# A change to a kernel

A Trainium2 kernel in raw Bass. Each change is traced through the code before it is run; then its result is given, and at the end why.

## The inputs

From the reference program:

~~~python
kernel_name = 'mk_metaformer_d1_conv_nchw128_r2_27ddea'
_drawn_inputs = setup_inputs
def setup_inputs(seed: int=0):
    np.random.seed(seed)
    _w = jnp.asarray
    def _rec_inputs():
        import jax
        import jax.numpy as jnp
        _gk = jax.random.key(seed)
        x = -7.109e-05 + 0.9999 * jax.random.normal(jax.random.fold_in(_gk, 1), (8, 64, 128, 128), jnp.float32)
        return x
    x = _rec_inputs()
    def _L0_conv_setup():
        import jax, jax.numpy as jnp
        import numpy as np
        C = 64
        GROUPS = 8
        EPS = 1e-05
        key = jax.random.key(seed)
        ks = jax.random.split(key, 7)
        x = jax.random.normal(ks[0], (8, C, 128, 128), dtype=jnp.float32)
        gn_w = jax.random.normal(ks[1], (C,), dtype=jnp.float32) * 0.02 + 1.0
        gn_b = jax.random.normal(ks[2], (C,), dtype=jnp.float32) * 0.02
        w1 = jax.random.normal(ks[3], (C, C), dtype=jnp.float32) * (1.0 / np.sqrt(C))
        b1 = jax.random.normal(ks[4], (C,), dtype=jnp.float32) * 0.02
        w2 = jax.random.normal(ks[5], (C, C), dtype=jnp.float32) * (1.0 / np.sqrt(C))
        b2 = jax.random.normal(ks[6], (C,), dtype=jnp.float32) * 0.02
        return {'x': x, 'gn_w': gn_w, 'gn_b': gn_b, 'w1': w1, 'b1': b1, 'w2': w2, 'b2': b2}
    _L0_conv_all = _L0_conv_setup()
    _L0_conv_in = {k: v for k, v in _L0_conv_all.items() if k in ('gn_w', 'gn_b', 'w1', 'b1', 'w2', 'b2')}
    del _L0_conv_all
    def _L0_ffn_setup():
        import jax, jax.numpy as jnp
        import numpy as np
        B, S, D, E, H, O, K = (256, 1024, 64, 32, 256, 64, 8)
        key = jax.random.key(seed)
        k0, k1, k2, k3 = jax.random.split(key, 4)
        x = jax.random.normal(k0, (B, S, D), dtype=jnp.float32)
        gate_w = jax.random.normal(k1, (E, D), dtype=jnp.float32) * (1.0 / np.sqrt(D))
        gate_b = jnp.zeros((E,), dtype=jnp.float32)
        weight1 = jax.random.uniform(k2, (E, D + 1, H), dtype=jnp.float32, minval=-1.0, maxval=1.0) * (1.0 / np.sqrt(D + 1))
        weight2 = jax.random.uniform(k3, (E, H + 1, O), dtype=jnp.float32, minval=-1.0, maxval=1.0) * (1.0 / np.sqrt(H + 1))
        return {'x': x, 'gate_w': gate_w, 'gate_b': gate_b, 'weight1': weight1, 'weight2': weight2}
    _L0_ffn_all = _L0_ffn_setup()
    _L0_ffn_in = {k: v for k, v in _L0_ffn_all.items() if k in ('gate_w', 'gate_b', 'weight1', 'weight2')}
    del _L0_ffn_all
    return {'x': x, 'L0_conv_gn_w': _L0_conv_in['gn_w'], 'L0_conv_gn_b': _L0_conv_in['gn_b'], 'L0_conv_w1': _L0_conv_in['w1'], 'L0_conv_b1': _L0_conv_in['b1'], 'L0_conv_w2': _L0_conv_in['w2'], 'L0_conv_b2': _L0_conv_in['b2'], 'L0_ffn_gate_w': _L0_ffn_in['gate_w'], 'L0_ffn_gate_b': _L0_ffn_in['gate_b'], 'L0_ffn_weight1': _L0_ffn_in['weight1'], 'L0_ffn_weight2': _L0_ffn_in['weight2']}
def setup_inputs(seed=0):
    import zlib
    import numpy as np
    out = dict(_drawn_inputs(seed))
    spreads = {'L0_ffn_gate_b': (0.0, 0.8)}
    factors = {'L0_conv_gn_w': 7.238,
     'L0_conv_gn_b': 8.0,
     'L0_conv_b1': 21.524,
     'L0_conv_b2': 5.331,
     'L0_ffn_gate_w': 8.0,
     'L0_ffn_weight1': 8.0,
     'L0_ffn_weight2': 8.0}
    for name, (base, spread) in spreads.items():
        noise = np.random.default_rng([zlib.crc32(name.encode()), seed]).standard_normal(out[name].shape)
        drawn = base * np.exp(spread * noise) if base else spread * noise
        out[name] = jnp.asarray(drawn.astype(out[name].dtype))
    for name, factor in factors.items():
        out[name] = (out[name] * factor).astype(out[name].dtype)
    return out
~~~

## The kernel

This version passes the check below. Parts that the changes do not touch are left out, as marked.

~~~python
from contextlib import ExitStack
import concourse.bass as bass
from concourse import mybir
F32 = mybir.dt.float32
F32R = mybir.dt.float32r
U32 = mybir.dt.uint32
ALU = mybir.AluOpType
ACT = mybir.ActivationFunctionType
AX = mybir.AxisListType
P = 128
C = 64
HALVES = 2
NB = 8
PIX = 128 * 128
HW = PIX // HALVES
CH = 512
SUB = 256
NCH = HW // CH
GRP = 4
NG = NCH // GRP
NE = 32
K = 8
HID = 256
EPS_C = 1e-6
EPS = 1e-5
GN_GROUP = 8
GATHERS = K * NE // P
ORDER = (0, 1, 5, 2, 3, 6, 4, 7)
SCATTERS = ((0, 0), (1, 0), (0, 1), (1, 1), (5, 0), (2, 0), (5, 1), (2, 1),
            (3, 0), (6, 0), (3, 1), (6, 1), (4, 0), (7, 0), (4, 1), (7, 1))
LOOPED = 5
PIECES = 4
PIECE = HW // 2 // PIECES
CAND = PIECES * K
MRG = 2 * CAND + PIECES
STEPS = NCH + 1
L_AT = {1: (0, 1), 2: (2, 3), 3: (4, 5), 8: (6, 7)}
C_AT = {s: tuple(range(GRP * (s - 4), GRP * (s - 3))) for s in range(4, 8)}
S_AT = {9: (0, 1), 10: (2, 3, 4, 5), 11: (6, 7, 8, 9), 12: (10, 11, 12, 13), 13: (14, 15)}
ADD_AT = {10: (0, 1), 11: (2, 3), 12: (4, 5), 13: (6, 7), 14: (8,), 15: (9,), 16: (10, 11)}
LATE_ADD_AT = {0: 12, 1: 13, 2: 14, 3: 15}
MAX_AT, FIND_AT, EXP_AT = {1: 0, 4: 1, 6: 2, 8: 3}, {1: 0, 5: 1, 7: 2, 9: 3}, {2: 0, 6: 1, 8: 2, 10: 3}
SUMX_AT = {0: (0, 1), 1: (2,), 2: (3,)}
PAIR_AT, NORM_AT = (10, 12, 14), (8, 9, 10)
MEAN_AT, RSTD_AT, GN_AT, MERGE_AT = 3, 8, 13, 11
NL, NSPREAD = 2 * PIECES, 2 * NCH
def place(b):
    return (b % 2, b // 2) if b < LOOPED else (b - LOOPED + 2, 0)
def spreads(s, p1, tl):
    def of(t):
        return ([("L", k) for k in L_AT.get(t, ())] if tl else []) + \
               ([("C", k) for k in C_AT.get(t, ())] + [("S", k) for k in S_AT.get(t, ())] if p1 else [])
    return of(s), sum(len(of(t)) for t in range(s))
def spread_pairs(it):
    if isinstance(it, int):
        return ((it + 1) * NSPREAD if it < 1 else
                2 * NSPREAD + (NL + NSPREAD) * min(it - 1, 6) + NL * max(it - 7, 0)) // 2
    return NSPREAD + (NL + NSPREAD) // 2 * (it - 1)
def chunk_of(s):
    return GRP * (s % GRP) + s // GRP
def spread_at(it, kind, k, p1, tl):
    every = [job for s in range(STEPS) for job in spreads(s, p1, tl)[0]]
    i = every.index((kind, k))
    return i % 2, spread_pairs(it) + i // 2 + 1
def mk_metaformer_kernel(nc, x, gn_w, gn_b, w1T, b1, w2T, b2, gateT, gate_b, e_w1, e_w2, *outs):
    ctx = ExitStack()
    with ctx:
        def sb(name, shape, dt=F32):
            return ctx.enter_context(nc.sbuf_tensor(name, shape, dt))
        def bank(name):
            return ctx.enter_context(nc.psum_tensor(name, [P, CH], F32))
        def sem(name):
            return ctx.enter_context(nc.semaphore(name))
# ... lines 74 to 77 left out
        tok = [sb(f"tok{i}", [P, HALVES, GRP, C]) for i in range(2)]
# ... lines 79 to 84 left out
        second = sb("second", [P, 1])
# ... lines 86 to 107 left out
        gs = sb("gs", [P, 2])
        gt = sb("gt", [P, 12])
        b1n = sb("b1n", [P, 2])
        spare = sb("spare", [P, 1])
        cnd = sb("cnd", [P, MRG])
        top_i = sb("top_i", [P, K], U32)
        top_hi = sb("top_hi", [P, K], U32)
# ... lines 115 to 127 left out
        pv = sb("pv", [NE, 2 * K])
        pvm = sb("pvm", [P, 2 * GATHERS, 4])
        pvt = sb("pvt", [P, 2 * GATHERS])
        offs = sb("offs", [P, 1])
        idxf = sb("idxf", [P, GATHERS])
        idx_all = sb("idx_all", [P, NB, GATHERS], U32)
        px_all = sb("px_all", [P, NB, GATHERS])
        tv_all = sb("tv_all", [P, NB, GATHERS])
        tr = sb("tr", [P, 6, NB * GATHERS])
        def batches(ap):
            return ap.rearrange("p (b g c) -> p b g c", b=NB, g=GATHERS)
        sqc_f = sqc[:].rearrange("p g n -> p (g n)")
        rows_all = batches(sqc_f[:, 0:NB * GATHERS * C])
# ... lines 141 to 164 left out
        w_in, x_in = sem("w_in"), [sem(f"x_in{m}") for m in range(NG)]
# ... lines 166 to 176 left out
        stored = [sem(f"stored{i}") for i in range(2)]
# ... lines 178 to 180 left out
        tval_done, pv_ready, rep_done, idx_ready = (sem(n) for n in ("tval_done", "pv_ready", "rep_done", "idx_ready"))
        rows_in = [sem("rows_in0"), sem("rows_in1")]
        scattered = [sem(f"scattered{i}") for i in range(len(outs))]
        late_ready, zero_ready, ht_ready = sem("late_ready"), sem("zero_ready"), sem("ht_ready")
        t2_done = sem("t2_done")
        ln_steps, rvar_ready, rln_done, ry_ready = (sem(n) for n in ("ln_steps", "rvar_ready", "rln_done", "ry_ready"))
        z_ready, pool_done, pooled_ready = (sem(n) for n in ("z_ready", "pool_done", "pooled_ready"))
        ew_in, l1_done, gelu_done, l2_done = (sem(n) for n in ("ew_in", "l1_done", "gelu_done", "l2_done"))
        eo_ready, ob_done, diag_ready = (sem(n) for n in ("eo_ready", "ob_done", "diag_ready"))
        pxr_done, eq_ready, z_done, add_done, row_ready = (
            sem(n) for n in ("pxr_done", "eq_ready", "z_done", "add_done", "row_ready"))
        pex_done, ebias_ready = sem("pex_done"), sem("ebias_ready")
        pool_steps, const_steps = sem("pool_steps"), sem("const_steps")
        x_h = x.rearrange("b c (h k m n) -> b h c k m n", h=HALVES, k=GRP, m=NG)
        out_ts = [o.rearrange("b (h j p t) c -> b j p h (t c)", h=HALVES, j=NCH, p=P) for o in outs]
        out_rows = [o.rearrange("b p c -> (b p) c") for o in outs]
        MEAN_STEPS, RSTD_STEPS, GN_STEPS, TAIL_STEPS = 1, 4, 7, 38
        def chunk(buf, s):
            j = chunk_of(s)
            return buf[:, CH * j:CH * (j + 1)]
        def piece(buf, i):
            return buf[:, PIECE * i:PIECE * (i + 1)]
        def used(eng, it, kind, k, p1, tl):
            bank, count = spread_at(it, kind, k, p1, tl)
            eng.wait_ge(bc_used[bank], count)
        def first(jobs):
            return len(jobs) // 2 if len(jobs) >= 4 else 0
        def wait(eng, s, value):
            if not isinstance(value, int) or value > 0:
                eng.wait_ge(s, value)
        def hold(eng, cell):
            eng.tensor_tensor(cell, second[:, 0:1], second[:, 0:1], ALU.mult)
        class Steps:
            def __init__(self, eng, s, base):
                self.eng, self.sem, self.base, self.n = eng, s, base, 0
            def __call__(self, ins):
                self.n += 1
                ins.then_inc(self.sem, 1)
                self.eng.wait_ge(self.sem, self.base + self.n)
        def newton(link, v, y, a, eps):
            link(nc.vector.scalar_tensor_tensor(out=a, in0=v, scalar=eps, in1=y, op0=ALU.add, op1=ALU.mult))
            link(nc.vector.scalar_tensor_tensor(out=a, in0=a, scalar=-0.5, in1=y, op0=ALU.mult, op1=ALU.mult))
        block = ctx.enter_context(nc.Block())
        @block.sync
        def _(sp):
            def load(b, m, slot):
                for h in range(HALVES):
                    dst = xs[slot][C * h:C * h + C, :].rearrange("c (k m n) -> c k m n", k=GRP, m=NG)[:, :, m, :]
                    src = x_h[b, h, :, :, m, :] if isinstance(b, int) else \
                        x_h[bass.ds(b, 1), h, :, :, m, :].rearrange("a c k n -> (a c) k n")
                    sp.dma_start(dst, src).then_inc(x_in[m], 16)
            for m in range(NG):
                load(0, m, 0)
            for vec, src in enumerate((gn_w, gn_b, b1, b2)):
                for h in range(HALVES):
                    sp.dma_start(vecs[C * h:C * h + C, vec:vec + 1], src.rearrange("(c a) -> c a", a=1)).then_inc(w_in, 16)
            sp.dma_start(gate_bias[:], gate_b.rearrange("(e a) -> e a", a=1)).then_inc(w_in, 16)
            sp.wait_ge(const_d, 1)
            for h in range(HALVES):
                r = slice(C * h, C * h + C)
                sp.dma_start(w1bd[r, r], w1T).then_inc(w_in, 16)
                sp.dma_start(w2bd[r, r], w2T).then_inc(w_in, 16)
                sp.dma_start(gbd[r, NE * h:NE * h + NE], gateT).then_inc(w_in, 16)
            sp.wait_ge(sumx_done, 1)
            for m in range(NG):
                load(1, m, 1)
            def load_weights(part):
                e = slice(NE // 4 * part, NE // 4 * (part + 1))
                if part == 0:
                    sp.wait_ge(grp_done, 7 * NG)
                    sp.dma_start(eb2, e_w2[:, HID, :]).then_inc(ew_in, 16)
                sp.dma_start(ew1[:, e], e_w1[e].rearrange("e d n -> d e n")).then_inc(ew_in, 16)
                for k in range(2):
                    sp.dma_start(ew2[:, e, k, :], e_w2[e, k * P:(k + 1) * P, :].rearrange("e p o -> p e o")).then_inc(ew_in, 16)
            def iteration(it, par, loads, i=None):
                for s in range(NCH + 1):
                    if isinstance(it, int) and it == NB - 1 and s in (2, 5, 8, 11):
                        load_weights((s - 2) // 3)
                    if s < NCH:
                        sp.wait_ge(tok_done, it * NCH + s + 1)
                        if isinstance(it, int):
                            q, at = place(it)
                            dst = out_ts[q][at, chunk_of(s)]
                        else:
                            dst = out_ts[par][bass.ds(i + 1 - par, 1), chunk_of(s)].rearrange("a p h n -> (a p) h n")
                        sp.dma_start(dst, tok[s % 2][:].rearrange("p h t c -> p h (t c)")).then_inc(stored[s % 2], 16)
                    if loads and (s > GRP and s % GRP == 1 or s == NCH):
                        m = NG - 1 if s == NCH else s // GRP - 1
                        sp.wait_ge(grp_done, it * NG + m + 1)
                        load(it + 2, m, par)
            iteration(0, 0, True)
            with sp.Fori(0, 2) as i:
                iteration(2 * i + 1, 1, True, i)
                iteration(2 * i + 2, 0, True, i)
            iteration(5, 1, True)
            iteration(6, 0, False)
            iteration(7, 1, False)
        @block.tensor
        def _(pe):
            def sub_sum(dst, src, s, sub, start):
                c, q = s % GRP, 2 * (s // GRP) + sub
                col = CH * chunk_of(s) if src.shape[-1] == HW else CH * (s % GRP)
                return pe.matmul(dst[32 * c:32 * c + 32], stat_w[:, q, :], src[:, col + SUB * sub:col + SUB * sub + SUB],
                                 start=start, stop=True, skip_group_check=True)
            def sum_group(dst, src, m, first):
                for sub in range(2):
                    for c in range(GRP):
                        mm = sub_sum(dst, src, GRP * m + c, sub, first and m == 0 and sub == 0)
                return mm
            def spread_chunk(dst, stat, j):
                c = j // GRP
                for sub in range(2):
                    w = 2 * C * (2 * (j % GRP) + sub)
                    mm = pe.matmul(dst[:, SUB * sub:SUB * sub + SUB], spread[32 * c:32 * c + 32, w:w + 2 * C],
                                   stat[32 * c:32 * c + 32, :], start=True, stop=True)
                return mm
            def iteration(it, par, p1, p2, tl):
# ... lines 298 to 319 left out
                def conv1(b, par, s):
                    if s == 0:
                        pe.wait_ge(w1n_ready, 2 * b + 1)
                    wait(pe, h_done, NCH * b + s)
                    pe.matmul(pc[:], w1n[par][:], chunk(us[par], s), start=True, stop=True).then_inc(c_done, 1)
                def conv2(s):
                    pe.wait_ge(h_done, NCH * b + s + 1)
                    wait(pe, x1_done, NCH * b + s)
                    pe.matmul(pd[:], w2bd[:], hid[s % 2][:], start=True, stop=True).then_inc(d_done, 1)
                def logits_and_tokens(s):
                    pe.wait_ge(x1_done, NCH * b + s + 1)
                    wait(pe, lcopy_done, NCH * b + s)
                    col = CH * chunk_of(s)
                    for slot in range(2):
                        mm = pe.matmul(lgp[C * slot:C * slot + C], gcen[:],
                                       xs[par][:, col + SUB * slot:col + SUB * slot + SUB], start=True, stop=True)
                    mm.then_inc(e_done, 1)
                    wait(pe, tok_done, NCH * b + s)
                    for k in range(4):
                        mm = pe.transpose(pt[:, P * k:P * k + P], xs[par][:, col + k:col + CH:4], ident[:])
                    mm.then_inc(t_done, 1)
                for s in range(STEPS):
# ... lines 342 to 399 left out
                    if p1 and s in SUMX_AT:
                        if s == 0:
                            wait(pe, w1n_ready, 2 * n)
                            if tl:
                                pe.wait_ge(idx_ready, t + 1)
                        for m in SUMX_AT[s]:
                            pe.wait_ge(x_in[m], 32 * (n + 1))
                            mm = sum_group(st1[:, 0:SUB], xs[nxt][:], m, True)
                        if m == NG - 1:
                            mm.then_inc(sumx_done, 1)
            def pool_rows(b0, b1):
                for b in range(b0, b1):
                    for g in range(GATHERS):
                        mm = pe.matmul(pc[0:C, NE * b:NE * b + NE], zs[:, b, g, :], esel[:],
                                       start=(g == 0), stop=(g == GATHERS - 1))
                mm.then_inc(pool_done, 1)
            def spread_pixels(p):
                pe.wait_ge(diag_ready, p + 1)
                wait(pe, eq_ready, p - 1)
                pe.matmul(bc[p % 2][:], ones[:], diags[p], start=True, stop=True).then_inc(pxr_done, 1)
# ... lines 420 to 422 left out
            pe.matmul(pe_b[:, 0:C], cen[:], gbd[:], start=True, stop=True).then_inc(const_t, 1)
            pe.wait_ge(const_v, 3)
            iteration(0, 0, True, True, False)
            with pe.Fori(0, 3) as i:
                iteration(2 * i + 1, 1, True, True, True)
                iteration(2 * i + 2, 0, True, True, True)
            iteration(7, 1, False, True, True)
            iteration(8, 0, False, False, True)
            spread_pixels(3)
# ... lines 432 to 457 left out
            def expert_rows(half):
                for i, b in enumerate(ORDER[4 * half:4 * half + 4]):
                    mm = pe.matmul((pe_b, pd)[half][:, C * i:C * i + C], eot[:, P * b:P * b + P], id2[:], start=True, stop=True)
                mm.then_inc(ob_done, 1)
            def add_rows(i):
                b = ORDER[i]
                pe.wait_ge(z_done, i + 1)
                wait(pe, row_ready, i - 1)
                for g in range(GATHERS):
                    col = GATHERS * C * (i // 2) + C * g
                    for f in range(GATHERS):
                        mm = pe.matmul(add_banks[i % 2][:, col:col + C], eq[:, b, f, P * g:P * g + P], zc[:, b, f, :],
                                       start=(f == 0), stop=(f == GATHERS - 1))
                mm.then_inc(add_done, 1)
# ... lines 472 to 478 left out
        def _(act):
            def rsqrt_start(v, ln, y, eps, ln_done, y_ready, count):
                nc.scalar.activation(ln, v, ACT.Ln, bias=eps).then_inc(ln_done, 1)
                act.wait_ge(ln_done, count)
                nc.scalar.activation(y, ln, ACT.Exp, scale=-0.5).then_inc(y_ready, 1)
            def token_rsqrt(part, b0, b1):
                act.wait_ge(rvar_ready, part + 1)
                n = slice(GATHERS * b0, GATHERS * b1)
                rsqrt_start(tr[:, 1, n], tr[:, 3, n], tr[:, 2, n], 0.0, rln_done, ry_ready, part + 1)
# ... lines 488 to 490 left out
                def relu(b, par, s):
                    act.wait_ge(c_done, NCH * b + s + 1)
                    wait(act, d_done, NCH * b + s - 1)
                    if s == 0:
                        act.wait_ge(w1n_ready, 2 * (b + 1))
                    nc.scalar.activation(hid[s % 2][:], pc[:], ACT.Relu, bias=b1n[:, par:par + 1]).then_inc(h_done, 1)
                def square_xc(k):
                    used(act, it, "C", k, p1, tl)
                    wait(act, sumsq_done, NG * n + k // GRP)
                    nc.scalar.activation(sqc[:, k % GRP, :], chunk(us[nxt], k), ACT.Square).then_inc(sqc_done, 1)
                def square_u(k):
                    used(act, it, "S", k, p1, tl)
                    wait(act, usq_done, NCH * n + k - 1)
                    if k == 0:
                        wait(act, gnred_ready, 2 * n)
                    nc.scalar.activation(junk[:, k % 2, :], chunk(us[nxt], k), ACT.Square,
                                         accum_out=gsq[:, k:k + 1]).then_inc(usq_done, 1)
# ... lines 508 to 550 left out
            nc.scalar.preload_act_table_set("natural_log_exp_and_others")
            iteration(-1, 1, True, False, False)
            iteration(0, 0, True, True, False)
            with act.Fori(0, 3) as i:
                iteration(2 * i + 1, 1, True, True, True)
                iteration(2 * i + 2, 0, True, True, True)
            iteration(7, 1, False, True, True)
            iteration(8, 0, False, False, True)
            token_rsqrt(1, 6, NB)
# ... lines 560 to 564 left out
        def _(dve):
            def iteration(it, par, p1, p2, tl):
# ... lines 567 to 569 left out
                def pix(i):
                    return cnd[:, CAND + K * i:CAND + K * (i + 1)]
# ... lines 572 to 586 left out
                for s in range(STEPS):
# ... lines 588 to 636 left out
                    if tl and s in MAX_AT:
                        i = MAX_AT[s]
                        for k in (2 * i, 2 * i + 1):
                            used(dve, it, "L", k, p1, tl)
                        hold(dve, spare[:, 0:1])
                        tail(nc.vector.max(cnd[:, K * i:K * i + K], piece(lg[nxt], i)))
                    if tl and s in FIND_AT:
                        i = FIND_AT[s]
                        hold(dve, spare[:, 0:1])
                        tail(nc.vector.max_index(top_i[:], cnd[:, K * i:K * i + K], piece(lg[nxt], i)))
                        nc.vector.tensor_scalar(nmax[:, i:i + 1], cnd[:, K * i:K * i + 1], -1.0, None, ALU.mult)
                        tail(nc.vector.tensor_scalar(top_hi[:], top_i[:], 0xFFFFFF00, None, ALU.bitwise_and))
                        tail(nc.vector.scalar_tensor_tensor(out=pix(i), in0=top_i[:], scalar=rowoff[:], in1=top_hi[:],
                                                            op0=ALU.add, op1=ALU.add))
                        nc.vector.tensor_scalar(pix(i), pix(i), float(2 * PIECE * i), None, ALU.add).then_inc(top_ready, 1)
                    if p2 and not p1 and s == 0:
                        nc.vector.tensor_copy(idx_all[:, LOOPED:LOOPED + 1, :], px_all[:, LOOPED:LOOPED + 1, :]).then_inc(late_ready, 1)
                    if p2 and not p1 and s == 2:
                        nc.vector.memset(ones[:], 1.0)
                    if tl and s == MERGE_AT + 1:
                        dve.wait_ge(mrg_done, t + 1)
                        m4 = mrg_p.rearrange("e (r k) -> e r k", r=4)
                        nc.vector.tensor_copy(cpix[:].rearrange("e (r k) -> e r k", r=4), m4[:, :, CAND:2 * CAND])
                        nc.vector.tensor_copy(csum[:].rearrange("e (r k) -> e r k", r=4), m4[:, :, 2 * CAND:])
                        tail(nc.vector.tensor_copy(cval[:].rearrange("e (r k) -> e r k", r=4), m4[:, :, 0:CAND]))
                        hold(dve, spare[:, 0:1])
                        tail(nc.vector.max(fval[:], cval[:]))
                        hold(dve, spare[:, 0:1])
                        tail(nc.vector.max_index(fpos[:], fval[:], cval[:]))
                        tail(nc.vector.tensor_tensor(gbm[:, 0:1], fval[:, 0:1], gate_bias[:], ALU.add))
                        nc.vector.tensor_tensor(gbm[:, 1:2], gate_bias[:], gbm[:, 0:1], ALU.subtract).then_inc(bias_ready, 1)
                        tail(nc.vector.tensor_copy(fposf[:], fpos[:]))
                    def pixels(half):
                        ks = slice(K // 2 * half, K // 2 * (half + 1))
                        onehot = onehots[p1]
                        shape = [NE, K // 2, 4 * CAND]
                        tail(nc.vector.tensor_tensor(onehot, iota[:].unsqueeze(1).broadcast_to(shape),
                                                     fposf[:, ks].unsqueeze(2).broadcast_to(shape), ALU.is_equal))
                        tail(nc.vector.tensor_tensor(onehot, onehot, cpix[:].unsqueeze(1).broadcast_to(shape), ALU.mult))
                        tail(nc.vector.tensor_reduce(pv[:, ks], onehot, AX.X, ALU.add))
# ... lines 677 to 712 left out
                    if tl and s == STEPS - 1:
                        dve.wait_ge(rep_done, t + 1)
                        tail(nc.vector.tensor_tensor(pvm[:], kmask[:].unsqueeze(1).broadcast_to([P, 2 * GATHERS, 4]),
                                                     rep_p.rearrange("p (a k) -> p a k", k=4), ALU.mult))
                        tail(nc.vector.tensor_reduce(pvt[:], pvm[:], AX.X, ALU.add))
                        tail(nc.vector.tensor_scalar(idxf[:], pvt[:, 0:GATHERS], 0.0 if isinstance(it, int) else offs[:],
                                                     None, ALU.add))
                        at = slice(t, t + 1) if isinstance(t, int) else bass.ds(t, 1)
                        nc.vector.tensor_copy(idx_all[:, at, :], idxf[:].unsqueeze(1))
                        nc.vector.tensor_copy(px_all[:, at, :], pvt[:, 0:GATHERS].unsqueeze(1))
                        tail(nc.vector.tensor_copy(tv_all[:, at, :], pvt[:, GATHERS:].unsqueeze(1)))
                        nc.vector.tensor_scalar(offs[:], offs[:], float(PIX * (1 - par)), None, ALU.add).then_inc(idx_ready, 1)
                        assert tail.n == TAIL_STEPS, tail.n
            lns = Steps(dve, ln_steps, 0)
            def token_norm(part, b0, b1, stages=(0, 1, 2)):
                n0, n1 = GATHERS * b0, GATHERS * b1
                shape = [P, n1 - n0, C]
                r = rows_all.rearrange("p b g c -> p (b g) c")[:, n0:n1]
                zz = zs.rearrange("p b g c -> p (b g) c")[:, n0:n1]
                q = zsq[part][:, 0:(n1 - n0) * C].rearrange("p (n c) -> p n c", c=C)
                mean, var, y, a, rs, ws = (tr[:, i, n0:n1] for i in range(6))
                if 0 in stages:
                    dve.wait_ge(rows_in[part], 16 * GATHERS * (b1 - b0))
                    lns(nc.vector.tensor_reduce(mean, r, AX.X, ALU.add))
                    lns(nc.vector.tensor_scalar(mean, mean, 1.0 / C, None, ALU.mult))
                    lns(nc.vector.tensor_tensor(zz, r, mean.unsqueeze(2).broadcast_to(shape), ALU.subtract))
                if 1 in stages:
                    lns(nc.vector.tensor_tensor(q, zz, zz, ALU.mult))
                    lns(nc.vector.tensor_reduce(var, q, AX.X, ALU.add))
                    nc.vector.tensor_scalar(var, var, 1.0 / C, EPS, ALU.mult, ALU.add).then_inc(rvar_ready, 1)
                if 2 in stages:
                    dve.wait_ge(ry_ready, part + 1)
                    newton(lns, var, y, a, 0.0)
                    lns(nc.vector.scalar_tensor_tensor(out=rs, in0=a, scalar=1.5, in1=y, op0=ALU.add, op1=ALU.mult))
                    lns(nc.vector.tensor_tensor(ws, rs, tv_all[:, b0:b1].rearrange("p b g -> p (b g)"), ALU.mult))
                    nc.vector.tensor_tensor(zz, zz, ws.unsqueeze(2).broadcast_to(shape), ALU.mult).then_inc(z_ready, 1)
            def diagonals(p):
                pairs = px_all[:, 2 * p:2 * p + 2, :].rearrange("p b g -> p (b g)")
                shape = [P, 2 * GATHERS, P]
                nc.vector.tensor_tensor(diags[p].rearrange("p (n i) -> p n i", i=P), ident[:].unsqueeze(1).broadcast_to(shape),
                                        pairs.unsqueeze(2).broadcast_to(shape), ALU.mult).then_inc(diag_ready, 1)
            def equal_pixels(p):
                dve.wait_ge(pxr_done, p + 1)
                for i, b in enumerate((2 * p, 2 * p + 1)):
                    for f in range(GATHERS):
                        ins = nc.vector.tensor_scalar(eq[:, b, f, :], bc[p % 2][:, SUB * i:SUB * i + SUB],
                                                      px_all[:, b, f:f + 1], None, ALU.is_equal)
                ins.then_inc(eq_ready, 1)
                dve.wait_ge(eq_ready, p + 1)
# ... lines 762 to 764 left out
            nc.vector.memset(gbd[:], 0.0).then_inc(const_d, 1)
            for r in range(4):
                nc.vector.memset(rowoff[32 * r:32 * r + 32, :], float(SUB * (r // 2) + HW * (r % 2)))
            nc.vector.memset(offs[:], 0.0).then_inc(idx_ready, 1)
            nc.vector.memset(gt[:, 10:11], EPS_C)
            cv(nc.vector.memset(stat_w[:], 0.0))
            sw = stat_w[:].rearrange("p q m -> p (q m)")
# ... lines 772 to 794 left out
            dve.wait_ge(const_t, 1)
            nc.vector.tensor_copy(gcen[:], pe_b[:, 0:C]).then_inc(const_v, 1)
            iteration(0, 0, True, True, False)
            with dve.Fori(0, 3) as i:
                iteration(2 * i + 1, 1, True, True, True)
                iteration(2 * i + 2, 0, True, True, True)
            iteration(7, 1, False, True, True)
            iteration(8, 0, False, False, True)
            diagonals(3)
# ... lines 804 to 824 left out
            def contributions(half):
                dve.wait_ge(ob_done, half + 1)
                shape = [P, GATHERS, C]
                for i, b in enumerate(ORDER[4 * half:4 * half + 4]):
                    nc.vector.tensor_tensor(zc[:, b], (pe_b, pd)[half][:, C * i:C * i + C].unsqueeze(1).broadcast_to(shape),
                                            tv_all[:, b].unsqueeze(2).broadcast_to(shape), ALU.mult).then_inc(z_done, 1)
            def result_rows(i):
                dve.wait_ge(add_done, i + 1)
                rv = rows_all[:, ORDER[i]].rearrange("p g c -> p (g c)")
                col = GATHERS * C * (i // 2)
                nc.vector.tensor_tensor(rv, rv, add_banks[i % 2][:, col:col + GATHERS * C], ALU.add).then_inc(row_ready, 1)
# ... lines 836 to 841 left out
        def _(pool):
# ... lines 843 to 855 left out
                                              channel_multiplier=-1)
            ins.then_inc(const_p, 1)
            def gather(b):
                last = max(b, LOOPED - 1)
                for q in range(2):
                    pool.wait_ge(stored[q], 16 * (NCH // 2) * (last + 1))
                pool.wait_ge(idx_ready, last + 2)
                pool.wait_ge(late_ready, 1)
                for g in range(GATHERS):
                    nc.gpsimd.indirect_dma_start(
                        rows_all[:, b, g, :], None, out_rows[place(b)[0]],
                        bass.IndirectOffsetOnAxis(ap=idx_all[:, b, g:g + 1], axis=0)).then_inc(rows_in[b >= 6], 16)
            def iteration(it, par, p1, p2, tl):
                b, n, t = it, it + 1, it - 1
                nxt = 1 - par
                for s in range(STEPS):
                    if p2 and not p1 and 1 <= s <= 6:
                        gather(s - 1)
                    if not p1 and not p2 and s == 0:
                        pool.wait_ge(idx_ready, NB)
                        pool.wait_ge(h_done, NCH * NB)
                        nc.gpsimd.memset(pool_f, 1.0)
                        nc.gpsimd.memset(eot, 0.0).then_inc(zero_ready, 1)
                    if p2 and s in LATE_ADD_AT:
                        k = LATE_ADD_AT[s]
                        pool.wait_ge(w1n_ready, 2 * (b + 1))
                        nc.gpsimd.tensor_tensor(chunk(xs[par], k), chunk(xs[par], k), chunk(us[par], k),
                                                ALU.add).then_inc(s_done, 1)
                    if p2 and s < NCH:
                        pool.wait_ge(x1_done, NCH * b + s + 1)
                        wait(pool, grp_done, NG * b + s // GRP)
                        xc = chunk(xs[par], s)
                        nc.gpsimd.tensor_tensor(sqx[:, s % GRP, :], xc, xc, ALU.mult).then_inc(sqx_done, 1)
                    if p1:
                        for k in ADD_AT.get(s, ()):
                            used(pool, it, "S", k, p1, tl)
                            nc.gpsimd.tensor_tensor(chunk(xs[nxt], k), chunk(xs[nxt], k), chunk(us[nxt], k),
                                                    ALU.add).then_inc(s_done, 1)
            pool.wait_ge(const_p, 2)
            iteration(-1, 1, True, False, False)
            iteration(0, 0, True, True, False)
            with pool.Fori(0, 3) as i:
                iteration(2 * i + 1, 1, True, True, True)
                iteration(2 * i + 2, 0, True, True, True)
            iteration(7, 1, False, True, True)
            iteration(8, 0, False, False, True)
            gather(6)
            gather(7)
            before = [0] * len(outs)
            for b, g in SCATTERS:
                pool.wait_ge(row_ready, ORDER.index(b) + 1)
                q = place(b)[0]
                wait(pool, scattered[q], 16 * before[q])
                nc.gpsimd.indirect_dma_start(
                    out_rows[q], bass.IndirectOffsetOnAxis(ap=idx_all[:, b, g:g + 1], axis=0),
                    rows_all[:, b, g, :], None).then_inc(scattered[q], 16)
                before[q] += 1
            for q in range(len(outs)):
                pool.wait_ge(scattered[q], 16 * before[q])
def kernel(x, L0_conv_gn_w, L0_conv_gn_b, L0_conv_w1, L0_conv_b1, L0_conv_w2, L0_conv_b2,
           L0_ffn_gate_w, L0_ffn_gate_b, L0_ffn_weight1, L0_ffn_weight2):
    import numpy as np
    import concourse.bacc as bacc
    from concourse.bass_utils import run_bass_kernel_spmd
    ins = {
        "x": np.ascontiguousarray(x).reshape(NB, C, PIX),
        "gn_w": L0_conv_gn_w, "gn_b": L0_conv_gn_b,
        "w1T": np.asarray(L0_conv_w1).T, "b1": L0_conv_b1,
        "w2T": np.asarray(L0_conv_w2).T, "b2": L0_conv_b2,
        "gateT": np.asarray(L0_ffn_gate_w).T, "gate_b": L0_ffn_gate_b,
        "e_w1": L0_ffn_weight1, "e_w2": L0_ffn_weight2,
    }
    nc = bacc.Bacc("TRN2", target_bir_lowering=False, num_devices=1)
    arrays, args = {}, []
    for name, a in ins.items():
        a = np.ascontiguousarray(a)
        arrays[f"in_{name}"] = a
        args.append(nc.dram_tensor(f"in_{name}", a.shape, mybir.dt.from_np(a.dtype), kind="ExternalInput").ap())
    places = [place(b) for b in range(NB)]
    names = [f"out_rows{q}" for q in range(max(q for q, _ in places) + 1)]
    for q, name in enumerate(names):
        count = sum(p[0] == q for p in places)
        args.append(nc.dram_tensor(name, (count, PIX, C), F32, kind="ExternalOutput").ap())
    mk_metaformer_kernel(nc, *args)
    r = run_bass_kernel_spmd(nc, [arrays], core_ids=[0])
    got = np.stack([r.results[0][names[q]][at] for q, at in places])
    return np.ascontiguousarray(got.transpose(0, 2, 1)).reshape(NB, C, 128, 128)
~~~

## The check

Each version is built for the chip and then run in the instruction-level simulator with its race detector on. The run must end, and the outputs must be finite and agree with the reference within bounds. A version can fail by a data race, a semaphore race, a deadlock, NaN or inf, wrong values, a read of memory that it has not written, or a refusal by the build. The simulator fills memory that was never written with NaN and refuses most reads of bytes that still belong to an earlier tile. The race detector takes semaphore waits and drains, with what follows from them, as order. Queue order serves between TensorE's matmuls and transposes, except in the row-tile case below; on another engine it does not order a compute instruction's write after an earlier compute instruction's read, whatever the distance. It also counts as data races, when nothing orders them, two engines on one PSUM bank and 32-partition quadrant, reads included; two matmuls from different row tiles of one tiling mode into one bank and quadrant; and two Pool instructions in which different Q7 cores both read or both write the same 16 partitions, the cores being counted from each operand's start partition. A wait on an engine's compute instruction covers its earlier compute instructions. Most reads of SBUF or PSUM bytes last written under another tensor's name are refused, padding included.

## Change 1, to the kernel above

~~~diff
--- before.py
+++ after.py
@@ -28,7 +28,6 @@
 ORDER = (0, 1, 5, 2, 3, 6, 4, 7)
 SCATTERS = ((0, 0), (1, 0), (0, 1), (1, 1), (5, 0), (2, 0), (5, 1), (2, 1),
             (3, 0), (6, 0), (3, 1), (6, 1), (4, 0), (7, 0), (4, 1), (7, 1))
-LOOPED = 5
 PIECES = 4
 PIECE = HW // 2 // PIECES
 CAND = PIECES * K
@@ -44,18 +43,14 @@
 PAIR_AT, NORM_AT = (10, 12, 14), (8, 9, 10)
 MEAN_AT, RSTD_AT, GN_AT, MERGE_AT = 3, 8, 13, 11
 NL, NSPREAD = 2 * PIECES, 2 * NCH
-def place(b):
-    return (b % 2, b // 2) if b < LOOPED else (b - LOOPED + 2, 0)
 def spreads(s, p1, tl):
     def of(t):
         return ([("L", k) for k in L_AT.get(t, ())] if tl else []) + \
                ([("C", k) for k in C_AT.get(t, ())] + [("S", k) for k in S_AT.get(t, ())] if p1 else [])
     return of(s), sum(len(of(t)) for t in range(s))
 def spread_pairs(it):
-    if isinstance(it, int):
-        return ((it + 1) * NSPREAD if it < 1 else
-                2 * NSPREAD + (NL + NSPREAD) * min(it - 1, 6) + NL * max(it - 7, 0)) // 2
-    return NSPREAD + (NL + NSPREAD) // 2 * (it - 1)
+    return ((it + 1) * NSPREAD if it < 1 else
+            2 * NSPREAD + (NL + NSPREAD) * min(it - 1, 6) + NL * max(it - 7, 0)) // 2
 def chunk_of(s):
     return GRP * (s % GRP) + s // GRP
 def spread_at(it, kind, k, p1, tl):
@@ -108,7 +103,6 @@
         gs = sb("gs", [P, 2])
         gt = sb("gt", [P, 12])
         b1n = sb("b1n", [P, 2])
-        spare = sb("spare", [P, 1])
         cnd = sb("cnd", [P, MRG])
         top_i = sb("top_i", [P, K], U32)
         top_hi = sb("top_hi", [P, K], U32)
@@ -128,8 +122,6 @@
         pv = sb("pv", [NE, 2 * K])
         pvm = sb("pvm", [P, 2 * GATHERS, 4])
         pvt = sb("pvt", [P, 2 * GATHERS])
-        offs = sb("offs", [P, 1])
-        idxf = sb("idxf", [P, GATHERS])
         idx_all = sb("idx_all", [P, NB, GATHERS], U32)
         px_all = sb("px_all", [P, NB, GATHERS])
         tv_all = sb("tv_all", [P, NB, GATHERS])
@@ -181,7 +173,7 @@
         tval_done, pv_ready, rep_done, idx_ready = (sem(n) for n in ("tval_done", "pv_ready", "rep_done", "idx_ready"))
         rows_in = [sem("rows_in0"), sem("rows_in1")]
         scattered = [sem(f"scattered{i}") for i in range(len(outs))]
-        late_ready, zero_ready, ht_ready = sem("late_ready"), sem("zero_ready"), sem("ht_ready")
+        zero_ready, ht_ready = sem("zero_ready"), sem("ht_ready")
         t2_done = sem("t2_done")
         ln_steps, rvar_ready, rln_done, ry_ready = (sem(n) for n in ("ln_steps", "rvar_ready", "rln_done", "ry_ready"))
         z_ready, pool_done, pooled_ready = (sem(n) for n in ("z_ready", "pool_done", "pooled_ready"))
@@ -192,9 +184,8 @@
         pex_done, ebias_ready = sem("pex_done"), sem("ebias_ready")
         pool_steps, const_steps = sem("pool_steps"), sem("const_steps")
         x_h = x.rearrange("b c (h k m n) -> b h c k m n", h=HALVES, k=GRP, m=NG)
-        out_ts = [o.rearrange("b (h j p t) c -> b j p h (t c)", h=HALVES, j=NCH, p=P) for o in outs]
-        out_rows = [o.rearrange("b p c -> (b p) c") for o in outs]
-        MEAN_STEPS, RSTD_STEPS, GN_STEPS, TAIL_STEPS = 1, 4, 7, 38
+        out_ts = [o.rearrange("(h j p t) c -> j p h (t c)", h=HALVES, j=NCH, p=P) for o in outs]
+        MEAN_STEPS, RSTD_STEPS, GN_STEPS, TAIL_STEPS = 1, 4, 7, 36
         def chunk(buf, s):
             j = chunk_of(s)
             return buf[:, CH * j:CH * (j + 1)]
@@ -206,10 +197,8 @@
         def first(jobs):
             return len(jobs) // 2 if len(jobs) >= 4 else 0
         def wait(eng, s, value):
-            if not isinstance(value, int) or value > 0:
+            if value > 0:
                 eng.wait_ge(s, value)
-        def hold(eng, cell):
-            eng.tensor_tensor(cell, second[:, 0:1], second[:, 0:1], ALU.mult)
         class Steps:
             def __init__(self, eng, s, base):
                 self.eng, self.sem, self.base, self.n = eng, s, base, 0
@@ -226,9 +215,7 @@
             def load(b, m, slot):
                 for h in range(HALVES):
                     dst = xs[slot][C * h:C * h + C, :].rearrange("c (k m n) -> c k m n", k=GRP, m=NG)[:, :, m, :]
-                    src = x_h[b, h, :, :, m, :] if isinstance(b, int) else \
-                        x_h[bass.ds(b, 1), h, :, :, m, :].rearrange("a c k n -> (a c) k n")
-                    sp.dma_start(dst, src).then_inc(x_in[m], 16)
+                    sp.dma_start(dst, x_h[b, h, :, :, m, :]).then_inc(x_in[m], 16)
             for m in range(NG):
                 load(0, m, 0)
             for vec, src in enumerate((gn_w, gn_b, b1, b2)):
@@ -252,29 +239,19 @@
                 sp.dma_start(ew1[:, e], e_w1[e].rearrange("e d n -> d e n")).then_inc(ew_in, 16)
                 for k in range(2):
                     sp.dma_start(ew2[:, e, k, :], e_w2[e, k * P:(k + 1) * P, :].rearrange("e p o -> p e o")).then_inc(ew_in, 16)
-            def iteration(it, par, loads, i=None):
+            def iteration(it, par, loads):
                 for s in range(NCH + 1):
-                    if isinstance(it, int) and it == NB - 1 and s in (2, 5, 8, 11):
+                    if it == NB - 1 and s in (2, 5, 8, 11):
                         load_weights((s - 2) // 3)
                     if s < NCH:
                         sp.wait_ge(tok_done, it * NCH + s + 1)
-                        if isinstance(it, int):
-                            q, at = place(it)
-                            dst = out_ts[q][at, chunk_of(s)]
-                        else:
-                            dst = out_ts[par][bass.ds(i + 1 - par, 1), chunk_of(s)].rearrange("a p h n -> (a p) h n")
-                        sp.dma_start(dst, tok[s % 2][:].rearrange("p h t c -> p h (t c)")).then_inc(stored[s % 2], 16)
+                        sp.dma_start(out_ts[it][chunk_of(s)], tok[s % 2][:].rearrange("p h t c -> p h (t c)")).then_inc(stored[s % 2], 16)
                     if loads and (s > GRP and s % GRP == 1 or s == NCH):
                         m = NG - 1 if s == NCH else s // GRP - 1
                         sp.wait_ge(grp_done, it * NG + m + 1)
                         load(it + 2, m, par)
-            iteration(0, 0, True)
-            with sp.Fori(0, 2) as i:
-                iteration(2 * i + 1, 1, True, i)
-                iteration(2 * i + 2, 0, True, i)
-            iteration(5, 1, True)
-            iteration(6, 0, False)
-            iteration(7, 1, False)
+            for it in range(NB):
+                iteration(it, it % 2, it + 2 < NB)
         @block.tensor
         def _(pe):
             def sub_sum(dst, src, s, sub, start):
@@ -401,7 +378,7 @@
                         if s == 0:
                             wait(pe, w1n_ready, 2 * n)
                             if tl:
-                                pe.wait_ge(idx_ready, t + 1)
+                                wait(pe, idx_ready, t)
                         for m in SUMX_AT[s]:
                             pe.wait_ge(x_in[m], 32 * (n + 1))
                             mm = sum_group(st1[:, 0:SUB], xs[nxt][:], m, True)
@@ -423,9 +400,8 @@
             pe.matmul(pe_b[:, 0:C], cen[:], gbd[:], start=True, stop=True).then_inc(const_t, 1)
             pe.wait_ge(const_v, 3)
             iteration(0, 0, True, True, False)
-            with pe.Fori(0, 3) as i:
-                iteration(2 * i + 1, 1, True, True, True)
-                iteration(2 * i + 2, 0, True, True, True)
+            for it in range(1, NB - 1):
+                iteration(it, it % 2, True, True, True)
             iteration(7, 1, False, True, True)
             iteration(8, 0, False, False, True)
             spread_pixels(3)
@@ -551,9 +527,8 @@
             nc.scalar.preload_act_table_set("natural_log_exp_and_others")
             iteration(-1, 1, True, False, False)
             iteration(0, 0, True, True, False)
-            with act.Fori(0, 3) as i:
-                iteration(2 * i + 1, 1, True, True, True)
-                iteration(2 * i + 2, 0, True, True, True)
+            for it in range(1, NB - 1):
+                iteration(it, it % 2, True, True, True)
             iteration(7, 1, False, True, True)
             iteration(8, 0, False, False, True)
             token_rsqrt(1, 6, NB)
@@ -638,19 +613,15 @@
                         i = MAX_AT[s]
                         for k in (2 * i, 2 * i + 1):
                             used(dve, it, "L", k, p1, tl)
-                        hold(dve, spare[:, 0:1])
                         tail(nc.vector.max(cnd[:, K * i:K * i + K], piece(lg[nxt], i)))
                     if tl and s in FIND_AT:
                         i = FIND_AT[s]
-                        hold(dve, spare[:, 0:1])
                         tail(nc.vector.max_index(top_i[:], cnd[:, K * i:K * i + K], piece(lg[nxt], i)))
                         nc.vector.tensor_scalar(nmax[:, i:i + 1], cnd[:, K * i:K * i + 1], -1.0, None, ALU.mult)
                         tail(nc.vector.tensor_scalar(top_hi[:], top_i[:], 0xFFFFFF00, None, ALU.bitwise_and))
                         tail(nc.vector.scalar_tensor_tensor(out=pix(i), in0=top_i[:], scalar=rowoff[:], in1=top_hi[:],
                                                             op0=ALU.add, op1=ALU.add))
                         nc.vector.tensor_scalar(pix(i), pix(i), float(2 * PIECE * i), None, ALU.add).then_inc(top_ready, 1)
-                    if p2 and not p1 and s == 0:
-                        nc.vector.tensor_copy(idx_all[:, LOOPED:LOOPED + 1, :], px_all[:, LOOPED:LOOPED + 1, :]).then_inc(late_ready, 1)
                     if p2 and not p1 and s == 2:
                         nc.vector.memset(ones[:], 1.0)
                     if tl and s == MERGE_AT + 1:
@@ -659,9 +630,7 @@
                         nc.vector.tensor_copy(cpix[:].rearrange("e (r k) -> e r k", r=4), m4[:, :, CAND:2 * CAND])
                         nc.vector.tensor_copy(csum[:].rearrange("e (r k) -> e r k", r=4), m4[:, :, 2 * CAND:])
                         tail(nc.vector.tensor_copy(cval[:].rearrange("e (r k) -> e r k", r=4), m4[:, :, 0:CAND]))
-                        hold(dve, spare[:, 0:1])
                         tail(nc.vector.max(fval[:], cval[:]))
-                        hold(dve, spare[:, 0:1])
                         tail(nc.vector.max_index(fpos[:], fval[:], cval[:]))
                         tail(nc.vector.tensor_tensor(gbm[:, 0:1], fval[:, 0:1], gate_bias[:], ALU.add))
                         nc.vector.tensor_tensor(gbm[:, 1:2], gate_bias[:], gbm[:, 0:1], ALU.subtract).then_inc(bias_ready, 1)
@@ -715,13 +684,9 @@
                         tail(nc.vector.tensor_tensor(pvm[:], kmask[:].unsqueeze(1).broadcast_to([P, 2 * GATHERS, 4]),
                                                      rep_p.rearrange("p (a k) -> p a k", k=4), ALU.mult))
                         tail(nc.vector.tensor_reduce(pvt[:], pvm[:], AX.X, ALU.add))
-                        tail(nc.vector.tensor_scalar(idxf[:], pvt[:, 0:GATHERS], 0.0 if isinstance(it, int) else offs[:],
-                                                     None, ALU.add))
-                        at = slice(t, t + 1) if isinstance(t, int) else bass.ds(t, 1)
-                        nc.vector.tensor_copy(idx_all[:, at, :], idxf[:].unsqueeze(1))
-                        nc.vector.tensor_copy(px_all[:, at, :], pvt[:, 0:GATHERS].unsqueeze(1))
-                        tail(nc.vector.tensor_copy(tv_all[:, at, :], pvt[:, GATHERS:].unsqueeze(1)))
-                        nc.vector.tensor_scalar(offs[:], offs[:], float(PIX * (1 - par)), None, ALU.add).then_inc(idx_ready, 1)
+                        nc.vector.tensor_copy(idx_all[:, t, :], pvt[:, 0:GATHERS])
+                        nc.vector.tensor_copy(px_all[:, t, :], pvt[:, 0:GATHERS])
+                        nc.vector.tensor_copy(tv_all[:, t, :], pvt[:, GATHERS:]).then_inc(idx_ready, 1)
                         assert tail.n == TAIL_STEPS, tail.n
             lns = Steps(dve, ln_steps, 0)
             def token_norm(part, b0, b1, stages=(0, 1, 2)):
@@ -747,6 +712,7 @@
                     lns(nc.vector.tensor_tensor(ws, rs, tv_all[:, b0:b1].rearrange("p b g -> p (b g)"), ALU.mult))
                     nc.vector.tensor_tensor(zz, zz, ws.unsqueeze(2).broadcast_to(shape), ALU.mult).then_inc(z_ready, 1)
             def diagonals(p):
+                dve.wait_ge(idx_ready, 2 * p + 2)
                 pairs = px_all[:, 2 * p:2 * p + 2, :].rearrange("p b g -> p (b g)")
                 shape = [P, 2 * GATHERS, P]
                 nc.vector.tensor_tensor(diags[p].rearrange("p (n i) -> p n i", i=P), ident[:].unsqueeze(1).broadcast_to(shape),
@@ -765,7 +731,6 @@
             nc.vector.memset(gbd[:], 0.0).then_inc(const_d, 1)
             for r in range(4):
                 nc.vector.memset(rowoff[32 * r:32 * r + 32, :], float(SUB * (r // 2) + HW * (r % 2)))
-            nc.vector.memset(offs[:], 0.0).then_inc(idx_ready, 1)
             nc.vector.memset(gt[:, 10:11], EPS_C)
             cv(nc.vector.memset(stat_w[:], 0.0))
             sw = stat_w[:].rearrange("p q m -> p (q m)")
@@ -795,9 +760,8 @@
             dve.wait_ge(const_t, 1)
             nc.vector.tensor_copy(gcen[:], pe_b[:, 0:C]).then_inc(const_v, 1)
             iteration(0, 0, True, True, False)
-            with dve.Fori(0, 3) as i:
-                iteration(2 * i + 1, 1, True, True, True)
-                iteration(2 * i + 2, 0, True, True, True)
+            for it in range(1, NB - 1):
+                iteration(it, it % 2, True, True, True)
             iteration(7, 1, False, True, True)
             iteration(8, 0, False, False, True)
             diagonals(3)
@@ -856,14 +820,12 @@
                                               channel_multiplier=-1)
             ins.then_inc(const_p, 1)
             def gather(b):
-                last = max(b, LOOPED - 1)
                 for q in range(2):
-                    pool.wait_ge(stored[q], 16 * (NCH // 2) * (last + 1))
-                pool.wait_ge(idx_ready, last + 2)
-                pool.wait_ge(late_ready, 1)
+                    pool.wait_ge(stored[q], 16 * (NCH // 2) * (b + 1))
+                pool.wait_ge(idx_ready, b + 1)
                 for g in range(GATHERS):
                     nc.gpsimd.indirect_dma_start(
-                        rows_all[:, b, g, :], None, out_rows[place(b)[0]],
+                        rows_all[:, b, g, :], None, outs[b],
                         bass.IndirectOffsetOnAxis(ap=idx_all[:, b, g:g + 1], axis=0)).then_inc(rows_in[b >= 6], 16)
             def iteration(it, par, p1, p2, tl):
                 b, n, t = it, it + 1, it - 1
@@ -894,9 +856,8 @@
             pool.wait_ge(const_p, 2)
             iteration(-1, 1, True, False, False)
             iteration(0, 0, True, True, False)
-            with pool.Fori(0, 3) as i:
-                iteration(2 * i + 1, 1, True, True, True)
-                iteration(2 * i + 2, 0, True, True, True)
+            for it in range(1, NB - 1):
+                iteration(it, it % 2, True, True, True)
             iteration(7, 1, False, True, True)
             iteration(8, 0, False, False, True)
             gather(6)
@@ -904,12 +865,11 @@
             before = [0] * len(outs)
             for b, g in SCATTERS:
                 pool.wait_ge(row_ready, ORDER.index(b) + 1)
-                q = place(b)[0]
-                wait(pool, scattered[q], 16 * before[q])
+                wait(pool, scattered[b], 16 * before[b])
                 nc.gpsimd.indirect_dma_start(
-                    out_rows[q], bass.IndirectOffsetOnAxis(ap=idx_all[:, b, g:g + 1], axis=0),
-                    rows_all[:, b, g, :], None).then_inc(scattered[q], 16)
-                before[q] += 1
+                    outs[b], bass.IndirectOffsetOnAxis(ap=idx_all[:, b, g:g + 1], axis=0),
+                    rows_all[:, b, g, :], None).then_inc(scattered[b], 16)
+                before[b] += 1
             for q in range(len(outs)):
                 pool.wait_ge(scattered[q], 16 * before[q])
 def kernel(x, L0_conv_gn_w, L0_conv_gn_b, L0_conv_w1, L0_conv_b1, L0_conv_w2, L0_conv_b2,
@@ -931,12 +891,10 @@
         a = np.ascontiguousarray(a)
         arrays[f"in_{name}"] = a
         args.append(nc.dram_tensor(f"in_{name}", a.shape, mybir.dt.from_np(a.dtype), kind="ExternalInput").ap())
-    places = [place(b) for b in range(NB)]
-    names = [f"out_rows{q}" for q in range(max(q for q, _ in places) + 1)]
-    for q, name in enumerate(names):
-        count = sum(p[0] == q for p in places)
-        args.append(nc.dram_tensor(name, (count, PIX, C), F32, kind="ExternalOutput").ap())
+    names = [f"out_rows{b}" for b in range(NB)]
+    for name in names:
+        args.append(nc.dram_tensor(name, (PIX, C), F32, kind="ExternalOutput").ap())
     mk_metaformer_kernel(nc, *args)
     r = run_bass_kernel_spmd(nc, [arrays], core_ids=[0])
-    got = np.stack([r.results[0][names[q]][at] for q, at in places])
+    got = np.stack([r.results[0][name] for name in names])
     return np.ascontiguousarray(got.transpose(0, 2, 1)).reshape(NB, C, 128, 128)
~~~

### Trace

1. The diff, hunk by hunk.
   - `LOOPED` and `place` go; `spread_pairs` keeps only its integer form.
   - `spare`, `offs`, `idxf` and `late_ready` go.
   - `out_ts` is built per batch, `out_rows` goes, and `TAIL_STEPS` goes from 38 to 36.
   - `wait` loses its symbolic case; `hold` goes.
   - Sync: `load`, the stores and the loop are unrolled over `it`.
   - Tensor: the `idx_ready` wait goes from `t + 1` to `t`. Tensor, Scalar, Vector and Pool loops become `for it in range(1, NB - 1)`.
   - Vector: four `hold` sites, the late copy into `idx_all`, the `idxf` step and the `offs` updates go; `idx_ready` is now raised by the `tv_all` copy; `diagonals` gains a wait.
   - Pool: `gather` waits per batch; scatters use `scattered[b]` and `outs[b]`.
   - Host: eight `(PIX, C)` outputs.

2. Loop trips. The old loop ran `2 * i + 1` with par 1 and `2 * i + 2` with par 0, for i = 0..2, so it = 1..6. The new loop gives it = 1..6 with `it % 2` = 1,0,1,0,1,0. Sync runs 0..7 with loads while `it + 2 < NB`, so 0..5, as before (6 and 7 had False). `it == NB - 1` still selects 7 for `load_weights`. The trips agree.

3. `spread_pairs`. NSPREAD = 32 and NL = 8. The old symbolic value at it = 1 is 32, at 3 is 32 + 20·2 = 72, at 6 is 132. The integer form gives 64/2 = 32, (64 + 80)/2 = 72 and (64 + 200)/2 = 132. The counts in `used` are unchanged.

4. Store layout. `"(h j p t) c -> j p h (t c)"` on (16384, 64) has h = 2, j = 16, p = 128, t = 4. `out_ts[it][chunk_of(s)]` is [128, 2, 256], matching `tok[s % 2]` viewed as `p h (t c)`. Host stacking in name order gives batches 0..7. Shapes close.

5. Does `TAIL_STEPS` agree? Two `tail(...)` calls vanish: the `idxf` step and the wrapper on the `tv_all` copy. The holds were never wrapped. 38 − 2 = 36, so the assertion holds.

6. Does removing the holds remove an order? `hold` only writes `spare` from `second`; no semaphore rises. Before `max`, the `used(dve, it, "L", ...)` waits remain. Before `max_index`, the value list `cnd` comes from a `max` wrapped in `tail`, which waits. `fval` and `cval` are likewise waited for. Each true dependency still has its semaphore, which by the Trainium skill's VectorE page removes the stale read of a same-engine read after write. Both inputs of `hold` started at one partition, so it was no party to that page's different-quadrant hang, and no new two-input instruction starts in different quadrants.

7. `idx_ready` counts. The initial `memset(offs...)` increment is gone, so after tail t the value is t + 1, with 8 as the final value. Tensor at it = 1 has t = 0 and skips the wait: no tail has read `rep_p` yet. At it = 2 it waits 1, raised after tail 0; at it = 6 it waits 5, raised after tail 4. The old t + 1 with the initial one meant the same tails.

8. Does the final `idx_ready` increment cover all three copies? It sits on the `tv_all` copy, after those into `idx_all` and `px_all` on the same engine; a wait on it covers earlier instructions. All three read `pvt`, whose reduction was waited for by `tail`. The next rewrite of `pvt` is an iteration later, behind many tail waits that cover these reads. Shapes are [128, 2] on both sides, and the uint32 destination receives the same pixel values as before, with no offset needed since each batch has its own tensor.

9. Are the unwaited copies read on Vector too soon? `diagonals(p)` now waits `2 * p + 2`: for p = 3 that is 8, met after iteration 8, whose t = 7. For p = 2 it is 6, met since iteration 6 ended. `equal_pixels` comes behind it, through `pxr_done`. `token_norm` for batches 0..5 reads `tv_all`, and iteration 7's tail waits cover that copy. For batches 6 and 7 its call is left out, but `diagonals(3)` with its wait of 8 comes directly after iteration 8, so it covers both.

10. Gather. In iteration 7, s = 1..6 calls `gather(0)` to `gather(5)`. For b = 0 the waits are `stored[q]` ≥ 128 and `idx_ready` ≥ 1; for b = 5, 768 and 6. Each batch puts 8 stores of 16 on each q, so 128 per batch. Could later stores fill an earlier batch's count? A store follows `tok_done`, and refilling `tok[s % 2]` must follow the earlier store from it; that waiting line is in the left-out part. By iteration 7, Pool has also passed `x1_done` waits for iteration 6, so batch 0..4 stores are far behind. For b = 5 the threshold is the earlier one exactly. Now batch b reads only `outs[b]`.

11. One Pool line is not in the diff: `pool.wait_ge(idx_ready, NB)` at iteration 8, s = 0. The old value 8 meant tails 0..6; now 8 means tail 7, the end of Vector's iteration 8. Can this lock? Pool does nothing else in iteration 8: the gather, late add, `sqx` and add branches need p1 or p2. What it withholds is `zero_ready`, gathers 6 and 7 and the scatters behind them. Those gathers raise `rows_in[1]`, read by part 1, after tail 7 anyway. `zero_ready` guards `pool_f` and `eot`, for pooled rows and expert outputs. Its waiter is left out. Expert work needs all eight batches, hence `gather(7)`, which already follows tail 7. A waiter inside iteration 8 would close a cycle, but no printed line shows one. For order the later wait is stricter, so it adds no race.

12. Scatters. `scattered` has 8 semaphores, indexed by b. For (0, 0) the wait is skipped; for (0, 1) it is 16; the final loop waits 32 on each. `row_ready` still precedes each, and the gather and stores of that batch are earlier through `rows_in`. Names: `outs[b]` is an access pattern of shape (PIX, C), a valid row table for axis 0. Semaphores grow by three less one, memory shrinks. Removed names in left-out lines cannot be checked.

13. Weighing. No printed line gives a race, a wrong index or a bad count. The riskiest new access is Vector's read of `px_all` and `tv_all` without the last tail wait; `dve.wait_ge(idx_ready, 2 * p + 2)` closes it. The remaining doubt is the unchanged `NB` wait of step 11, which could hang only with a `zero_ready` wait inside iteration 8. The forecast is a pass.

Verdict before the run: it passes the check (chance of passing: 77 in 100).

### Result

The version passed the check. It also gave the right result on a Trainium2 chip.

## Why change 1 passed

A near version failed with a data race:

~~~text
RaceCondition: Single-core race (core 0)
READ(px_all) without proper synchronization with prior op WRITE(px_all) which is DVE instruction #1226, but this READ is only synchronized with DVE instructions through #1224.
Prior Instruction I-8953 : DVE TensorCopy out=[dt.float32@px_all_set+14:[[16, 128], [1, 2]]] in=[dt.float32@pvt_set:[[4, 128], [1, 2]]] 
Current Instruction I-8955 : DVE TensorTensor out=[dt.float32@lg0_set+1024:[[4096, 128], [1, 512]]] in=[dt.float32@ident_set:[[128, 128], [0, 4], [1, 128]], dt.float32@px_all_set+12:[[16, 128], [1, 4], [0, 128]]] op=AluOpType.mult  update:S[diag_ready]++1
~~~

From that version to this one:

~~~diff
--- before.py
+++ after.py
@@ -713,4 +713,5 @@
                     nc.vector.tensor_tensor(zz, zz, ws.unsqueeze(2).broadcast_to(shape), ALU.mult).then_inc(z_ready, 1)
             def diagonals(p):
+                dve.wait_ge(idx_ready, 2 * p + 2)
                 pairs = px_all[:, 2 * p:2 * p + 2, :].rearrange("p b g -> p (b g)")
                 shape = [P, 2 * GATHERS, P]
~~~

The easiest place to break is the end of each tail. The change drops the step wait on the `tv_all` copy, so the copies into `idx_all`, `px_all` and `tv_all` leave Vector with only `.then_inc(idx_ready, 1)` on the last of them. `diagonals(3)` comes directly after `iteration(8, 0, False, False, True)` and reads `px_all` for batches 6 and 7. The added `dve.wait_ge(idx_ready, 2 * p + 2)` waits for 8 there, and `idx_ready` now rises once per tail, so 8 means that tail 7 has ended. A wait on the `tv_all` copy covers the `px_all` copy before it.

The near version lacks only that wait. Its message names the pair: a TensorCopy from `pvt` into `px_all` at element 14 (batch 7 at two per batch), DVE instruction #1226, and a TensorTensor with `update:S[diag_ready]++1` reading `px_all` from element 12, ordered only through #1224. In the kernel before the change, `tail(nc.vector.tensor_copy(tv_all[:, at, :], ...))` waited after the `px_all` copy and gave that order.

The rule, from the check and the message: a read after a write on Vector needs a semaphore wait or an explicit drain.

Pool's `pool.wait_ge(idx_ready, NB)` now means tail 7, and the run completed with it.

The trace in hindsight. The forecast was right. Step 9 decided it: it asked whether the unwaited copies are read too soon and closed the question with the wait of 8 in `diagonals(3)`. Step 8 gave the coverage of all three copies. No step that the verdict rests on is false, but step 6's clause that `hold` "was no party" to the hang goes too far: by the VectorE page an instruction whose two inputs start in one quadrant can still be the later one of a hanging pair. Step 9's reading of `token_norm` for part 1, and step 11's waiter on `zero_ready`, rested on left-out lines; step 10's guard on refilling `tok` did too. The result settles the doubt in step 11: the later meaning of `pool.wait_ge(idx_ready, NB)` does not deadlock.

To carry over. When unrolling a loop drops a wait at the end of a Vector sequence, find the first later Vector reader of each buffer written there and check that it stands behind a wait for a semaphore raised by that write or by a later compute instruction of the same engine, behind an explicit drain, or behind a wait from which one of these follows through another engine.
